# A change to a kernel

A Trainium2 kernel in raw Bass. Each change is traced through the code before it is run; then its result is given, and at the end why.

## The inputs

The reference program's inputs, by name, type and shape:

~~~text
x: float32 [1, 64, 512]
ctx_4096: float32 [1, 6272, 512]
mask_BxSxS2_ff0: float32 [1, 64, 6272]
L0_xattn_wq: float32 [512, 4096]
L0_xattn_wk: float32 [512, 1024]
L0_xattn_wv: float32 [512, 1024]
L0_xattn_wo: float32 [4096, 512]
L0_attn_w1: float32 [512, 512]
L0_attn_w2: float32 [512, 512]
L0_attn_b2: float32 [512]
L0_attn_sparse_mask: float32 [512, 512]
L0_ffn_W_res: float32 [16, 512]
L0_ffn_W_pre: float32 [4, 512]
L0_ffn_W_post: float32 [4, 512]
L0_ffn_H_res_base: float32 [4, 4]
L0_ffn_H_pre_base: float32 [4]
L0_ffn_H_post_base: float32 [4]
L0_ffn_gate: float32 [1]
L0_ffn_W_branch: float32 [128, 128]
~~~

## The kernel

This version passes the check below. Parts that the changes do not touch are left out, as marked.

~~~python
from contextlib import ExitStack
import concourse.bass as bass
from concourse import mybir
F32 = mybir.dt.float32
F32R = mybir.dt.float32r
F16 = mybir.dt.float16
ALU = mybir.AluOpType
ACT = mybir.ActivationFunctionType
AX_X = mybir.AxisListType.X
P = 128
D = 512
DC = D // P
TOK = 64
KEYS = 6272
HQ, HKV, DH = 32, 8, 128
HALF = DH // 2
KT = 7
BK = KT * P
NB = KEYS // BK
HB = BK // 2
UNITS = HKV // 2
QC = HQ // HKV * TOK
VPIECES = 4
SCALE = float(DH) ** -0.5
EPS = 1e-5
RMS_EPS = 1.1920929e-07
NS = 4
SINK = 50
INV_TAU = 10.0
SPREAD_MAX = 57.0
SUM_SCALE = 2.0 ** -41
SPREAD_FLOOR = 80.0
assert NB * BK == KEYS and UNITS == 4
def v_tiles(p):
    return range(2 * p, min(2 * p + 2, KT))
PT_TILES = (range(0, 4), range(4, KT))
LIFT = 32768.0
SC = 2 * DH
STAGED = [p for k in range(HKV) for p in (("wv" if k % 2 else "wk", k // 2), ("wq", 2 * k), ("wq", 2 * k + 1))]
def place_of(n):
    return n if n < 6 else 6 + (n - 6) % 3
def turn_of(n):
    return 1 if n < 6 else (n - 6) // 3 + 1
def halves():
    return slice(0, D // 2), slice(D // 2, D)
def need(eng, sem, value):
    if isinstance(value, int) and value <= 0:
        return
    eng.wait_ge(sem, value)
def perceiver(nc, A):
    with ExitStack() as ctx:
        def sb(name, shape, dt=F32):
            return ctx.enter_context(nc.sbuf_tensor(name, shape, dt))
        def ps(name, shape):
            return ctx.enter_context(nc.psum_tensor(name, shape, F32))
        def sem(name):
            return ctx.enter_context(nc.semaphore(name))
        base = -(-nc.sbuf_base // 32) * 32
        at = [base]
        def region(nbytes):
            here = at[0]
            at[0] += nbytes
            return here
        def place(name, shape, dt, where):
            return nc.alloc_sbuf_tensor_at(name, shape, dt, offset=where)
        R_WK_HI, R_WK_LO, R_WV_HI, R_WV_LO = (region(4 * DC * HKV * DH) for _ in range(4))
        R_CT_HI, R_CT_LO = (region(4 * DC * BK) for _ in range(2))
        R_V = region(4 * 2 * KT * 2 * DH)
        R_S = region(4 * 2 * BK)
        R_PLANES = region(2 * 2 * 2 * BK)
        R_TURNED = region(2 * 2 * KT * QC)
        R_PT = region(4 * 2 * KT * QC)
        R_KT = region(4 * 2 * 2 * BK)
        R_QT = region(4 * 2 * HQ * TOK)
        R_ROPE = region(4 * (3 * BK + 4 * HB))
        R_ACC = region(4 * HKV * QC)
        R_RAW = region(4 * KT * DC * P)
        arena = sb("arena", [P, (at[0] - base) // 4 + 16])
        assert arena is not None
        wk_hi = place("wk_hi", [P, DC, HKV * DH], F32R, R_WK_HI)
        wk_lo = place("wk_lo", [P, DC, HKV * DH], F32R, R_WK_LO)
        wv_hi = place("wv_hi", [P, DC, HKV * DH], F32R, R_WV_HI)
        wv_lo = place("wv_lo", [P, DC, HKV * DH], F32R, R_WV_LO)
        ct_hi = place("ct_hi", [P, DC, BK], F32R, R_CT_HI)
        ct_lo = place("ct_lo", [P, DC, BK], F32R, R_CT_LO)
        v_hi = place("v_hi", [P, KT, 2 * DH], F32R, R_V)
        v_lo = place("v_lo", [P, KT, 2 * DH], F32R, R_V + 4 * KT * 2 * DH)
        scores = place("scores", [P, 2, BK], F32, R_S)
        planes = place("planes", [P, 2, 2, BK], F16, R_PLANES)
        turned = place("turned", [P, 2, 2, KT, P], F16, R_TURNED)
        pt_hi = place("pt_hi", [P, KT, QC], F32R, R_PT)
        pt_lo = place("pt_lo", [P, KT, QC], F32R, R_PT + 4 * KT * QC)
        acc = place("acc", [P, HKV, QC], F32, R_ACC)
        ctx_raw = place("ctx_raw", [P, KT, DC, P], F32, R_RAW)
        STAGE_AT = [R_V, R_V + 4096, R_V + 8192, R_PT, R_PT + 4096, R_PT + 8192, R_RAW, R_RAW + 4096, R_RAW + 8192]
        stage = [place(f"stage{i}", [P, DC, SC], F32, a) for i, a in enumerate(STAGE_AT)]
        wk_f = [place("wk_f_hi", [P, DC, HKV * DH], F32, R_WK_HI), place("wk_f_lo", [P, DC, HKV * DH], F32, R_WK_LO)]
        w1_sb, w2t_sb = (w[:, :, 0:D] for w in wk_f)
        smask_sb, mixw = (w[:, :, D:2 * D] for w in wk_f)
        def both(name, shape, where):
            return place(name, shape, F32, where), place(name + "_lo", shape, F32R, where)
        WO_FIRST = [0, 4, 7, 11, 18, 25, 29, 32]
        WO_PARTS = len(WO_FIRST) - 1
        wo_early = both("wo_early", [P, 7, D], R_RAW)
        wo_wv = both("wo_wv", [P, DC, 2, D], R_WV_HI)
        wo_ct = both("wo_ct", [P, 7, D], R_CT_HI)
        wo_kt = both("wo_kt", [P, 7, D], R_KT)
        wo_rope = both("wo_rope", [P, 4, D], R_ROPE)
        wo_wk = both("wo_wk", [P, DC, 2, D], R_WK_HI)
        wo_raw, wo_lo = ([early[:, 0:4, :], early[:, 4:7, :], wv[:, :, 1, :], ct[:, :, :], kt[:, :, :], rope[:, :, :],
                          wk[:, 0:3, 1, :]]
                         for early, wv, ct, kt, rope, wk in zip(wo_early, wo_wv, wo_ct, wo_kt, wo_rope, wo_wk))
        wo_hi_wv = [place("wo_hi_wv0", [P, DC, 2, D], F32R, R_WV_HI), place("wo_hi_wv1", [P, DC, 2, D], F32R, R_WV_LO)]
        wo_hi_wk = [place("wo_hi_wk0", [P, DC, 2, D], F32R, R_WK_HI), place("wo_hi_wk1", [P, DC, 2, D], F32R, R_WK_LO)]
        wo_hi = [wo_hi_wv[0][:, :, 0, :], wo_hi_wv[1][:, 0:3, 0, :], wo_hi_wv[1][:, :, 1, :],
                 place("wo_hi_ct", [P, 7, D], F32R, R_CT_LO)[:, :, :], place("wo_hi_qt", [P, 7, D], F32R, R_QT)[:, :, :],
                 wo_hi_wk[0][:, :, 0, :], wo_hi_wk[1][:, 0:3, 0, :]]
        ACC2_AT = [R_ACC - 8192 + 2048 * k for k in range(4)] + [R_WV_LO + 3 * 4096, R_QT + 7 * 2048, R_ACC, R_ACC + 2048]
        acc2 = [place(f"acc2_{k}", [P, 4, 2, TOK], F32R, at) for k, at in enumerate(ACC2_AT)]
        assert R_CT_LO == R_CT_HI + 4 * 7 * D and R_ACC - 4 * HKV * QC >= R_ROPE + 4 * 4 * D
        kt_hi = place("kt_hi", [P, 2, BK], F32R, R_KT)
        kt_lo = place("kt_lo", [P, 2, BK], F32R, R_KT + 4 * 2 * BK)
        qt_hi = place("qt_hi", [P, HQ * TOK], F32R, R_QT)
        qt_lo = place("qt_lo", [P, HQ * TOK], F32R, R_QT + 4 * HQ * TOK)
        mask_sb, cos_sb, sin_sb = (place(name, [P, BK], F32, R_ROPE + 4 * k * BK)
                                   for k, name in enumerate(("mask_sb", "cos_sb", "sin_sb")))
        rc = place("rc", [P, 2, HB], F32, R_ROPE + 4 * 3 * BK)
        rs = place("rs", [P, 2, HB], F32, R_ROPE + 4 * (3 * BK + 2 * HB))
        rq = sb("rq", [P, QC])
        rqs = sb("rqs", [P, QC])
        ident = sb("ident", [P, P])
        x_sb = sb("x_sb", [P, D])
        xnT = sb("xnT", [P, DC, TOK])
        qtab = sb("qtab", [P, 2, TOK])
        bnst = sb("bnst", [TOK, 2, 6])
        mv = sb("mv", [TOK, 4])
        n_run = sb("n_run", [P, 2, 16])
# ... lines 138 to 181 left out
        p_kv = [ps(f"p_kv{i}", [P, 512]) for i in range(4)]
        p_o = ps("p_o", [P, 512])
        p_f = ps("p_f", [P, 512])
        x_loaded = sem("x_loaded")
        ident_loaded = sem("ident_loaded")
        qtab_loaded = sem("qtab_loaded")
        tail_loaded = sem("tail_loaded")
        stage_loaded = [sem(f"stage_loaded{i}") for i in range(len(STAGE_AT))]
        ctx_loaded = [sem(f"ctx_loaded{t}") for t in range(KT)]
        rope_loaded = sem("rope_loaded")
        mask_loaded = sem("mask_loaded")
        w12_loaded = sem("w12_loaded")
        smask_loaded = sem("smask_loaded")
        wo_loaded = [sem(f"wo_loaded{i}") for i in range(WO_PARTS)]
        wo_hi_ready = [sem(f"wo_hi_ready{i}") for i in range(WO_PARTS)]
        wo_lo_ready = [sem(f"wo_lo_ready{i}") for i in range(WO_PARTS)]
        acc_hi_ready = sem("acc_hi_ready")
        acc_lo_ready = sem("acc_lo_ready")
        w_hi_ready = sem("w_hi_ready")
        w_lo_ready = sem("w_lo_ready")
        ctx_hi_ready = sem("ctx_hi_ready")
        ctx_lo_ready = sem("ctx_lo_ready")
        q_projected = sem("q_projected")
        q_products = sem("q_products")
        q_rotated = sem("q_rotated")
        q_hi_ready = sem("q_hi_ready")
        q_lo_ready = sem("q_lo_ready")
        k_projected = sem("k_projected")
        v_projected = sem("v_projected")
        k_products = sem("k_products")
        k_rotated = sem("k_rotated")
        k_hi_ready = sem("k_hi_ready")
        k_lo_ready = sem("k_lo_ready")
        v_hi_ready = sem("v_hi_ready")
        v_lo_ready = sem("v_lo_ready")
        scores_ready = sem("scores_ready")
        scores_masked = sem("scores_masked")
        factor_ready = sem("factor_ready")
        probs_ready = sem("probs_ready")
        sums_kept = sem("sums_kept")
        plane_hi_ready = sem("plane_hi_ready")
        planes_ready = sem("planes_ready")
        hi_turned = [sem(f"hi_turned{i}") for i in range(2)]
        lo_turned = [sem(f"lo_turned{i}") for i in range(2)]
        b2_loaded = sem("b2_loaded")
        pt_hi_ready = sem("pt_hi_ready")
        pt_lo_ready = sem("pt_lo_ready")
        pv_done = sem("pv_done")
        factor_spread = sem("factor_spread")
        acc_scaled = sem("acc_scaled")
        acc_added = sem("acc_added")
        acc_cleared = sem("acc_cleared")
        dve_step = sem("dve_step")
        act_step = sem("act_step")
        pool_step = sem("pool_step")
        pe_step = sem("pe_step")
        out_stored = sem("out_stored")
        sk_shifted = sem("sk_shifted")
        sk_exp = sem("sk_exp")
        sk_summed = sem("sk_summed")
        sk_ln = sem("sk_ln")
        sk_state = sem("sk_state")
        sk_linear = sem("sk_linear")
        sk_cleared = sem("sk_cleared")
        kz_ready = sem("kz_ready")
        inv_spread = sem("inv_spread")
        acc_normal = sem("acc_normal")
        PE_XNT = 1
        PE_Y, PE_X1T, PE_Z, PE_XNT3, PE_LOGITS, PE_WIDE, PE_XPT, PE_BR, PE_BASE, PE_OUT = 6, 7, 8, 10, 11, 12, 13, 14, 15, 16
        DVE_VAR, DVE_XN, DVE_XNT = 6, 7, 8
        DVE_MIX = DVE_XNT
        DVE_LINV = DVE_MIX + 2 + 1
        DVE_MIXED = DVE_LINV + 2
        DVE_VAR2, DVE_XN2, DVE_XNT2 = DVE_MIXED + 6, DVE_MIXED + 7, DVE_MIXED + 8
        DVE_Z = DVE_XNT2 + 1
        DVE_VAR3, DVE_XF = DVE_Z + 1 + 6, DVE_Z + 1 + 7
        DVE_SQ, DVE_XNT3, DVE_MS = DVE_XF + 1, DVE_XF + 2, DVE_XF + 3
        DVE_GATE = DVE_MS + 3
        DVE_LG = DVE_GATE + 1
        DVE_SHIFT = DVE_LG + 3
        DVE_SPREAD = DVE_SHIFT + 1
        DVE_HP = DVE_SPREAD + 3
        DVE_FLAG = DVE_HP + 2
        DVE_HG = DVE_FLAG + 1
        DVE_END = DVE_HG + 3 * NS
        ACT_GELU, ACT_GATE, ACT_K, ACT_HP, ACT_GX, ACT_PRE, ACT_XPT, ACT_POST, ACT_YBR, ACT_RES, ACT_END = 1, 3, 4, 5, 6, 7, 8, 9, 10, 11, 12
        POOL_RSTD1, POOL_RSTD2, POOL_RSTD3, POOL_RRMS = 2, 3, 4, 5
        block = ctx.enter_context(nc.Block())
        @block.sync
        def _(sp):
            def load_stage(n):
                kind, i = STAGED[n]
                k, r = divmod(n, 3)
                if 6 <= n < 9:
                    sp.wait_ge(ctx_hi_ready, KT)
                    sp.wait_ge(ctx_lo_ready, KT)
                elif n >= 9 and r == 0:
                    sp.wait_ge(w_hi_ready, k)
# ... lines 280 to 285 left out
            def load_rope(b):
                need(sp, k_products, 16 * b)
                sp.dma_start(cos_sb[:, :], A["cosT"][:, bass.ds(b * BK, BK)]).then_inc(rope_loaded, 16)
                sp.dma_start(sin_sb[:, :], A["sinT"][:, bass.ds(b * BK, BK)]).then_inc(rope_loaded, 16)
            def load_ctx(b, t):
                need(sp, ctx_hi_ready, KT * (b - 1) + t + 1)
                need(sp, ctx_lo_ready, KT * (b - 1) + t + 1)
                sp.dma_start(ctx_raw[:, t, :, :],
                             A["ctxT"][:, bass.ds(b * BK + t * P, P)].rearrange("(c p) n -> p c n", p=P)
                             ).then_inc(ctx_loaded[t], 16)
            def turn_probs(h, i):
                for plane, written, read, done in ((0, plane_hi_ready, pt_hi_ready, hi_turned),
                                                   (1, planes_ready, pt_lo_ready, lo_turned)):
                    sp.wait_ge(written, 2 * h + i + 1)
                    need(sp, read, 2 * (h - 1) + i + 1)
                    sp.dma_start_transpose(turned[:, i, plane, :, :], planes[:, i, plane, :]).then_inc(done[i], 16)
            def load_mask(b):
                need(sp, scores_masked, 16 * b)
                for h in range(2):
                    sp.dma_start(mask_sb[h * TOK:(h + 1) * TOK, :], A["mask"][:, bass.ds(b * BK, BK)]
                                 ).then_inc(mask_loaded, 16)
# ... lines 307 to 313 left out
            load_rope(0)
            for t in range(4, KT):
                load_ctx(0, t)
            sp.dma_start(qtab[:, :, :], A["qrope"]).then_inc(qtab_loaded, 16)
# ... lines 318 to 327 left out
            for h in range(HKV):
# ... lines 329 to 337 left out
                if h == HKV - 3:
                    sp.wait_ge(w_hi_ready, HKV)
                    sp.wait_ge(w_lo_ready, HKV)
                    sp.wait_ge(q_projected, 2 * HKV)
                    for t in range(KT):
                        load_ctx(1, t)
            def sp_block(b):
                for h in range(HKV):
                    if h == HKV - 2:
                        load_rope(b + 1)
                    if h == HKV - 1:
                        load_mask(b + 1)
                    for i in range(2):
                        turn_probs(HKV * b + h, i)
                    for t in range(2 * h, min(2 * h + 2, KT)):
                        load_ctx(b + 1, t)
            for b in range(1, NB - 1):
                sp_block(b)
            def load_wo(i):
                a, z = WO_FIRST[i], WO_FIRST[i + 1]
                sp.dma_start(wo_raw[i], A["wo"][a * P:z * P, :].rearrange("(h p) n -> p h n", p=P)
                             ).then_inc(wo_loaded[i], 16)
            sp.wait_ge(ctx_hi_ready, KT * NB)
            sp.wait_ge(ctx_lo_ready, KT * NB)
            for h in range(HKV):
                if h == HKV - 1:
# ... lines 364 to 392 left out
            sp.wait_ge(out_stored, 16)
        def split_matmul(out, w_hi, w_lo, x_hi, x_lo, start, stop):
            nc.tensor.matmul(out, w_hi, x_hi, start=start, stop=False)
            nc.tensor.matmul(out, w_hi, x_lo, start=False, stop=False)
            return nc.tensor.matmul(out, w_lo, x_hi, start=False, stop=stop)
        def pe_project_k(pe, b, g, i):
            u = UNITS * b + g
            head, half = 2 * g + i // 2, i % 2
            need(pe, v_lo_ready, 4 * (u - 1) + i + 1)
            if i < 2 and g == 0:
                tiles = KT * b + (i + 1) * KT // 2 + 1 - i
                pe.wait_ge(ctx_hi_ready, tiles)
                pe.wait_ge(ctx_lo_ready, tiles)
# ... lines 406 to 408 left out
            for c in range(DC):
                w = slice(head * DH, (head + 1) * DH)
                last = split_matmul(p_kv[i][:, 0:HB], wk_hi[:, c, w], wk_lo[:, c, w],
                                    ct_hi[:, c, cols], ct_lo[:, c, cols], c == 0, c == DC - 1)
            last.then_inc(k_projected, 1)
        def pe_project_v(pe, b, g, i):
            u = UNITS * b + g
            pe.wait_ge(k_products, 4 * u + i + 1)
            if i == 0 and isinstance(b, int) and b == 0:
                pe.wait_ge(w_lo_ready, 2 * g + 2)
            for j, t in enumerate(v_tiles(i)):
                for c in range(DC):
                    k = slice(t * P, (t + 1) * P)
                    w = slice(g * 2 * DH, (g + 1) * 2 * DH)
                    last = split_matmul(p_kv[i][:, j * 2 * DH:(j + 1) * 2 * DH], ct_hi[:, c, k], ct_lo[:, c, k],
                                        wv_hi[:, c, w], wv_lo[:, c, w], c == 0, c == DC - 1)
            last.then_inc(v_projected, 1)
        def pe_project_q(pe, k):
            need(pe, q_products, k)
            for r in range(2):
                n = 3 * k + 1 + r
                pe.wait_ge(stage_loaded[place_of(n)], 16 * turn_of(n))
                for j in range(2):
                    for c in range(DC):
                        last = nc.tensor.matmul(p_f[:, QC + (2 * r + j) * TOK:QC + (2 * r + j + 1) * TOK],
                                                stage[place_of(n)][:, c, j * DH:(j + 1) * DH], xnT[:, c, :],
                                                start=(c == 0), stop=(c == DC - 1))
                last.then_inc(q_projected, 1)
        def pe_scores(pe, b, g, s, i):
            u = UNITS * b + g
            h = 2 * u + s
            if i == 0:
                pe.wait_ge(k_lo_ready, 4 * u + 2 * s + 2)
                if isinstance(b, int) and b == 0:
                    pe.wait_ge(q_lo_ready, 2 * g + s + 1)
            need(pe, scores_masked, 2 * h + i)
            q = slice((2 * g + s) * QC + i * P, (2 * g + s) * QC + (i + 1) * P)
            for f in range(2):
                k = slice(f * HB, (f + 1) * HB)
                last = split_matmul(p_s[:, f, 0:HB], qt_hi[:, q], qt_lo[:, q], kt_hi[:, s, k], kt_lo[:, s, k], True, True)
            last.then_inc(scores_ready, 1)
        def pe_spread(pe, h, s, g, src):
            for i in range(2):
                col = 2 * (2 * g + s) + i
                last = nc.tensor.transpose(p_f[:, i * P:(i + 1) * P], src[:, col:col + 1].to_broadcast([P, P]), ident[:, :])
            last.then_inc(factor_spread, 1)
        def pe_pv(pe, h, s, p, v_count):
            if p == 0:
                pe.wait_ge(pt_hi_ready, 2 * h + 2)
                pe.wait_ge(pt_lo_ready, 2 * h + 2)
                need(pe, acc_added, h)
            pe.wait_ge(v_lo_ready, v_count + 2 * p + 2)
            for t in PT_TILES[p]:
                w = slice(s * DH, (s + 1) * DH)
                last = split_matmul(p_o[:, 0:QC], v_hi[:, t, w], v_lo[:, t, w], pt_hi[:, t, :], pt_lo[:, t, :],
                                    t == 0, t == KT - 1)
            last.then_inc(pv_done, 1)
        def pe_slot(pe, b, g, s, prev=True, last=False):
            u = UNITS * b + g
            h = 2 * u + s
            pg, psn = (g, 0) if s else ((g - 1) % UNITS, 1)
            v_count = 4 * u if s else 4 * (u - 1)
            def fill(i):
                if s == 0:
                    pe_project_v(pe, b, g, i)
                elif g < UNITS - 1:
                    pe_project_k(pe, b, g + 1, i)
                elif not last:
                    pe_project_k(pe, b + 1, 0, i)
                else:
                    pe_mix(pe, i)
            if prev:
                pe.wait_ge(factor_ready, 2 * h)
                need(pe, acc_scaled, h - 1)
                if b == 0:
                    pe.wait_ge(q_products, min(h + 2, HKV))
                pe_spread(pe, h - 1, psn, pg, fac)
            pe_scores(pe, b, g, s, 0)
            fill(0)
            if b == 0 and h + 2 < HKV:
                need(pe, acc_scaled, h)
                pe_project_q(pe, h + 2)
            pe_scores(pe, b, g, s, 1)
            if s == 1:
                fill(1)
            if prev:
                pe_pv(pe, h - 1, psn, 0, v_count)
            fill(1 + s)
            if prev:
                pe_pv(pe, h - 1, psn, 1, v_count)
            for i in range(2 + s, VPIECES):
                if last and (g, s, i) == (UNITS - 1, 1, VPIECES - 1):
                    for k in range(2):
                        pe_inverse(pe, k)
                fill(i)
        def pe_inverse(pe, k):
            if k < 2:
                pe.wait_ge(dve_step, DVE_LINV)
                pe.wait_ge(scores_masked, 16 * NB)
            else:
                pe.wait_ge(acc_normal, k - 1)
            for i in range(4):
                col = 4 * k + i
                last = nc.tensor.transpose(p_s[:, k % 2, i * P:(i + 1) * P],
                                           l_inv[:, col:col + 1].to_broadcast([P, P]), ident[:, :])
            last.then_inc(inv_spread, 1)
        def pe_mix(pe, i):
            if i == 0:
                pe.wait_ge(w12_loaded, 32)
            pe.wait_ge(v_lo_ready, 16 * NB - 3 + i)
            for c in range(DC):
                last = nc.tensor.matmul(p_kv[i][:, :], w1_sb[:, c, i * P:(i + 1) * P], w2t_sb[:, c, :],
                                        start=(c == 0), stop=(c == DC - 1))
            last.then_inc(pe_step, 1)
        @block.tensor
        def _(pe):
            def keep_awake(n):
                for _ in range(n):
                    nc.tensor.transpose(p_s[:, 0, 0:P], ident[:, :], ident[:, :])
            pe.wait_ge(ident_loaded, 16)
            pe.wait_ge(dve_step, DVE_XN)
            for c in range(DC):
                last = nc.tensor.transpose(p_o[:, c * TOK:(c + 1) * TOK], xn[:, c * P:(c + 1) * P], ident[0:TOK, 0:TOK])
            last.then_inc(pe_step, 1)
            for i in range(3):
# ... lines 534 to 537 left out
            pe_project_q(pe, 1)
            def pe_block(b, first=False, last=False):
                for g in range(UNITS):
                    for s in range(2):
                        pe_slot(pe, b, g, s, prev=not (first and g == 0 and s == 0), last=last)
# ... lines 543 to 546 left out
            def project_out(first, end):
                for hq in range(first, end):
# ... lines 549 to 555 left out
                    sums = acc2[hq // 4][:, hq % 4, :, :].rearrange("p s t -> p (s t)")
                    nc.tensor.matmul(p_kv[0][:, :], sums, wo_hi[i][:, hq - WO_FIRST[i], :], start=(hq == 0), stop=False)
                    last = nc.tensor.matmul(p_kv[0][:, :], sums, wo_lo[i][:, hq - WO_FIRST[i], :], start=False,
                                            stop=(hq == HQ - 1))
                return last
# ... lines 561 to 572 left out
            def transpose_rows(src):
                for c in range(DC):
                    last = nc.tensor.transpose(p_f[:, c * TOK:(c + 1) * TOK], src[:, c * P:(c + 1) * P], ident[0:TOK, 0:TOK])
                last.then_inc(pe_step, 1)
            pe.wait_ge(dve_step, DVE_XN2)
            transpose_rows(xn)
            keep_awake(4)
            pe.wait_ge(dve_step, DVE_XNT2)
            for bank, half in zip((p_o, p_kv[2]), halves()):
                for c in range(DC):
                    last = nc.tensor.matmul(bank[0:TOK, 0:D // 2], xnT[:, c, :], mixw[:, c, half], start=(c == 0),
                                            stop=(c == DC - 1))
                last.then_inc(pe_step, 1)
# ... lines 586 to 589 left out
            for c in range(DC):
                last = nc.tensor.matmul(p_o[0:TOK, 0:24], xnT[:, c, :], wf_sb[:, c, :], start=(c == 0), stop=(c == DC - 1))
            last.then_inc(pe_step, 1)
            pe.wait_ge(dve_step, DVE_SPREAD)
            nc.tensor.transpose(p_kv[3][0:1, 0:TOK], zlim[:, 0:1], ident[0:TOK, 0:TOK]).then_inc(pe_step, 1)
            def stream(n):
                return slice(n * P, (n + 1) * P)
            pe.wait_ge(act_step, ACT_PRE)
            for n in range(NS):
                last = nc.tensor.matmul(p_f[:, 0:TOK], xf[:, stream(n)], w_pre[:, n, :], start=(n == 0), stop=(n == NS - 1))
            last.then_inc(pe_step, 1)
            places = ((p_kv[0][0:TOK, 0:3 * P], 0, 3), (p_kv[1][0:TOK, 0:P], 3, NS))
            eye = ident[0:TOK, 0:TOK]
            for out, a, z in places:
                nc.tensor.matmul(out, eye, x2[:, a * P:z * P], start=True, stop=False)
                nc.tensor.matmul(out, eye, t0[:, a * P:z * P], start=False, stop=False)
            pe.wait_ge(act_step, ACT_XPT)
            nc.tensor.matmul(p_kv[2][0:TOK, 0:P], xpT[:, :], wb_sb[:, :], start=True, stop=True).then_inc(pe_step, 1)
            pe.wait_ge(act_step, ACT_YBR)
            for out, a, z in places:
                for n in range(a, z):
                    last = nc.tensor.matmul(out[:, (n - a) * P:(n - a + 1) * P], w_post[:, n, :], ybr[:, :], start=False,
                                            stop=(n == 2))
            last.then_inc(pe_step, 1)
            pe.wait_ge(act_step, ACT_RES)
            for j in range(NS):
                last = nc.tensor.matmul(p_kv[1][0:TOK, 0:P], w_res[:, j, :], xf[:, stream(j)], start=False, stop=(j == NS - 1))
            last.then_inc(pe_step, 1)
        def act_v_hi(act, b, g, i):
            u = UNITS * b + g
            act.wait_ge(v_projected, 4 * u + i + 1)
            need(act, pv_done, 2 * (2 * u - 1) + i // 2 + 1)
            n = len(v_tiles(i)) * 2 * DH
            nc.scalar.activation(v_hi[:, 2 * i:2 * i + len(v_tiles(i)), :].rearrange("p t n -> p (t n)"),
                                 p_kv[i][:, 0:n], ACT.Copy).then_inc(v_hi_ready, 1)
        def act_k_hi(act, b, g, i):
            u = UNITS * b + g
            act.wait_ge(k_rotated, 4 * u + i + 1)
            f = i % 2
            nc.scalar.activation(kt_hi[:, i // 2, f * HB:(f + 1) * HB], rc[:, i % 2, 0:HB], ACT.Copy).then_inc(k_hi_ready, 1)
        def act_pt(act, h, i):
            need(act, pv_done, 2 * h)
            if isinstance(h, int) and h == 0:
                act.wait_ge(q_projected, 4)
            q = slice(i * P, (i + 1) * P)
            for plane, dst, ready, landed in ((0, pt_hi, pt_hi_ready, hi_turned), (1, pt_lo, pt_lo_ready, lo_turned)):
                act.wait_ge(landed[i], 16 * (h + 1))
                nc.scalar.activation(dst[:, :, q], turned[:, i, plane, :, :], ACT.Copy, scale=1.0 / LIFT).then_inc(ready, 1)
        def act_exp(act, b, g, s, i):
            n = 2 * (2 * (UNITS * b + g) + s) + i
            col = 2 * (2 * g + s) + i
            c = slice(col, col + 1)
            act.wait_ge(scores_masked, n + 1)
            nc.scalar.activation(fac[:, c], n_run[:, (b + 1) % 2, c], ACT.Exp, bias=n_run[:, b % 2, c], scale=-1.0
                                 ).then_inc(factor_ready, 1)
            nc.scalar.activation(scores[:, i, :], scores[:, i, :], ACT.Exp, bias=n_run[:, b % 2, c], scale=-1.0,
                                 accum_out=rsum[:, c]).then_inc(probs_ready, 1)
        def act_plane(act, b, g, s, i):
            h = 2 * (UNITS * b + g) + s
            act.wait_ge(probs_ready, 2 * h + i + 1)
            need(act, hi_turned[i], 16 * h)
            nc.scalar.activation(planes[:, i, 0, :], scores[:, i, :], ACT.Copy, scale=LIFT).then_inc(plane_hi_ready, 1)
        def act_wo_hi(act, i):
            act.wait_ge(wo_loaded[i], 16)
            if i < 2:
                act.wait_ge(v_projected, 16 * NB - 8)
            elif i < 4:
                act.wait_ge(v_projected, 16 * NB)
            elif i == 4:
                act.wait_ge(scores_ready, 16 * NB)
            else:
                act.wait_ge(pe_step, PE_XNT + VPIECES)
            nc.scalar.activation(wo_hi[i], wo_raw[i], ACT.Copy).then_inc(wo_hi_ready[i], 1)
        def act_acc_hi(act, k):
            act.wait_ge(acc_normal, k + 1)
            if k == 3:
                act.wait_ge(acc_lo_ready, 2)
            for n in range(2 * k, 2 * k + 2):
                nc.scalar.activation(acc2[n][:, :, 0, :], acc[:, n, :].rearrange("p (r t) -> p r t", t=TOK), ACT.Copy
                                     ).then_inc(acc_hi_ready, 1)
        @block.scalar
        def _(act):
            def w_hi(k):
                n = 3 * k
                act.wait_ge(stage_loaded[place_of(n)], 16 * turn_of(n))
                dst = (wv_hi if k % 2 else wk_hi)[:, :, k // 2 * SC:(k // 2 + 1) * SC]
                nc.scalar.activation(dst, stage[place_of(n)][:, :, :], ACT.Copy).then_inc(w_hi_ready, 1)
            def ctx_hi(b, t):
                act.wait_ge(ctx_loaded[t], 16 * (b + 1))
                need(act, v_projected, 16 * (b - 1) + 13 + t // 2)
                nc.scalar.activation(ct_hi[:, :, t * P:(t + 1) * P], ctx_raw[:, t, :, :], ACT.Copy).then_inc(ctx_hi_ready, 1)
            def q_hi(k):
                act.wait_ge(q_rotated, k + 1)
                nc.scalar.activation(qt_hi[:, k * QC:(k + 1) * QC], rq[:, :], ACT.Copy).then_inc(q_hi_ready, 1)
            w_hi(0)
            for t in range(KT):
# ... lines 686 to 691 left out
            q_hi(1)
            def act_slot(b, g, s, prev=True, last=False):
                h = 2 * (UNITS * b + g) + s
                def keys(i):
                    if g < UNITS - 1:
                        act_k_hi(act, b, g + 1, i)
                    elif not last:
                        act_k_hi(act, b + 1, 0, i)
                def split_ctx(at, *tiles):
                    if (g, s) == (UNITS - 1, at) and not last:
                        for t in tiles:
                            ctx_hi(b + 1, t)
# ... lines 704 to 728 left out
                else:
# ... lines 730 to 740 left out
                    if last and g == 1:
                        act_wo_hi(act, 0)
            def act_block(b, first=False, last=False):
                for g in range(UNITS):
                    for s in range(2):
                        act_slot(b, g, s, prev=not (first and g == 0 and s == 0), last=last)
# ... lines 747 to 768 left out
            def diagonals(dst, weights):
                for n in range(NS):
                    last = nc.scalar.activation(dst[:, n, :], ident[0:TOK, 0:TOK], ACT.Copy, scale=weights[:, n:n + 1])
                last.then_inc(act_step, 1)
# ... lines 773 to 797 left out
        def _(pool):
            def w_lo(k):
                n = 3 * k
                cols = slice(k // 2 * SC, (k // 2 + 1) * SC)
                hi, lo = (wv_hi, wv_lo) if k % 2 else (wk_hi, wk_lo)
                pool.wait_ge(stage_loaded[place_of(n)], 16 * turn_of(n))
                pool.wait_ge(w_hi_ready, k + 1)
                nc.gpsimd.tensor_tensor(lo[:, :, cols], stage[place_of(n)][:, :, :], hi[:, :, cols].bitcast(F32),
                                        ALU.subtract).then_inc(w_lo_ready, 1)
            def rotate_q(k):
                pool.wait_ge(q_products, k + 1)
                nc.gpsimd.tensor_tensor(rq[:, :], rq[:, :], rqs[:, :], ALU.add).then_inc(q_rotated, 1)
                pool.wait_ge(q_rotated, k + 1)
                pool.wait_ge(q_hi_ready, k + 1)
                cols = slice(k * QC, (k + 1) * QC)
                nc.gpsimd.tensor_tensor(qt_lo[:, cols], rq[:, :], qt_hi[:, cols].bitcast(F32), ALU.subtract
                                        ).then_inc(q_lo_ready, 1)
            def rotate(b, g, i):
                u = UNITS * b + g
                pool.wait_ge(k_products, 4 * u + i + 1)
                nc.gpsimd.tensor_tensor(rc[:, i % 2, 0:HB], rc[:, i % 2, 0:HB], rs[:, i % 2, 0:HB], ALU.add
                                        ).then_inc(k_rotated, 1)
                pool.wait_ge(k_rotated, 4 * u + i + 1)
                pool.wait_ge(k_hi_ready, 4 * u + i + 1)
                f = slice((i % 2) * HB, (i % 2 + 1) * HB)
                nc.gpsimd.tensor_tensor(kt_lo[:, i // 2, f], rc[:, i % 2, 0:HB], kt_hi[:, i // 2, f].bitcast(F32),
                                        ALU.subtract).then_inc(k_lo_ready, 1)
# ... lines 825 to 836 left out
            def wo_low(i):
                pool.wait_ge(wo_hi_ready[i], 1)
                nc.gpsimd.tensor_tensor(wo_lo[i], wo_raw[i], wo_hi[i].bitcast(F32), ALU.subtract).then_inc(wo_lo_ready[i], 1)
# ... lines 840 to 865 left out
        def _(dve):
            count = [0]
            def step(ins, expect=None, wait=True):
                count[0] += 1
                ins.then_inc(dve_step, 1)
                if wait:
                    dve.wait_ge(dve_step, count[0])
                assert expect is None or expect == count[0], (expect, count[0])
            def half_stats(src, k, half):
                step(nc.vector.bn_stats(bnst[:, k, :], src[:, half]))
            def layer_stats(var_at):
                step(nc.vector.bn_aggr(mv[:, 0:2], bnst[:, :, :]))
                step(nc.vector.tensor_scalar(mv[:, 1:2], mv[:, 1:2], EPS, None, ALU.add), var_at)
            def normalise(dst, src, pool_at, at):
                dve.wait_ge(pool_step, pool_at)
                step(nc.vector.tensor_scalar(dst[:, :], src[:, :], mv[:, 0:1], mv[:, 2:3], ALU.subtract, ALU.mult), at)
            def ctx_lo(b, t):
                dve.wait_ge(ctx_hi_ready, KT * b + t + 1)
                dve.wait_ge(ctx_loaded[t], 16 * (b + 1))
                k = slice(t * P, (t + 1) * P)
                nc.vector.tensor_tensor(ct_lo[:, :, k], ctx_raw[:, t, :, :], ct_hi[:, :, k].bitcast(F32), ALU.subtract
                                        ).then_inc(ctx_lo_ready, 1)
            def q_rope(k):
# ... lines 889 to 892 left out
                def heads(x):
                    return x.rearrange("p (h t) -> p h t", t=TOK)
                for dst, frm, tab in ((rq, slice(0, P), 0), (rqs, slice(0, HALF), 1), (rqs, slice(HALF, P), 1)):
                    src = frm if tab == 0 else slice(HALF - frm.start, P + HALF - frm.stop)
                    last = nc.vector.tensor_tensor(heads(dst[frm, :]), heads(p_f[src, QC:2 * QC]),
                                                   qtab[src, tab:tab + 1, :].to_broadcast([frm.stop - frm.start, 4, TOK]),
                                                   ALU.mult)
                last.then_inc(q_products, 1)
            def k_rope(b, g, i):
                u = UNITS * b + g
                dve.wait_ge(k_projected, 4 * u + i + 1)
                need(dve, k_lo_ready, 4 * u + i - 1)
                if i == 0 and g == 0:
                    dve.wait_ge(rope_loaded, 32 * (b + 1))
                f = slice((i % 2) * HB, (i % 2 + 1) * HB)
                src = p_kv[i]
                nc.vector.tensor_tensor(rc[:, i % 2, 0:HB], src[:, 0:HB], cos_sb[:, f], ALU.mult)
                nc.vector.tensor_tensor(rs[0:HALF, i % 2, 0:HB], src[HALF:P, 0:HB], sin_sb[HALF:P, f], ALU.mult)
                nc.vector.tensor_tensor(rs[HALF:P, i % 2, 0:HB], src[0:HALF, 0:HB], sin_sb[0:HALF, f], ALU.mult)\
                    .then_inc(k_products, 1)
            def v_low(b, g, i):
                u = UNITS * b + g
                dve.wait_ge(v_hi_ready, 4 * u + i + 1)
                n = len(v_tiles(i))
                tiles = slice(2 * i, 2 * i + n)
                nc.vector.tensor_tensor(v_lo[:, tiles, :].rearrange("p t n -> p (t n)"), p_kv[i][:, 0:n * 2 * DH],
                                        v_hi[:, tiles, :].bitcast(F32).rearrange("p t n -> p (t n)"), ALU.subtract
                                        ).then_inc(v_lo_ready, 1)
            def plane_low(b, g, s, i):
                h = 2 * (UNITS * b + g) + s
                dve.wait_ge(plane_hi_ready, 2 * h + i + 1)
                need(dve, lo_turned[i], 16 * h)
                nc.vector.scalar_tensor_tensor(out=planes[:, i, 1, :], in0=scores[:, i, :], scalar=LIFT,
                                               in1=planes[:, i, 0, :], op0=ALU.mult, op1=ALU.subtract
                                               ).then_inc(planes_ready, 1)
            def mask_scores(b, g, s, i):
                h = 2 * (UNITS * b + g) + s
                n = 2 * h + i
                col = 2 * (2 * g + s) + i
                c = slice(col, col + 1)
                dve.wait_ge(scores_ready, n + 1)
                if i == 0:
                    if g == 0 and s == 0:
                        dve.wait_ge(mask_loaded, 32 * (b + 1))
                    need(dve, scores_masked, 2 * h)
                need(dve, planes_ready, 2 * (h - 1) + i + 1)
                nc.vector.tensor_tensor_reduce(out=scores[:, i, :].rearrange("p (f n) -> p f n", f=2),
                                               in0=p_s[:, :, 0:HB], in1=mask_sb[:, :].rearrange("p (f n) -> p f n", f=2),
                                               scale=-1.0, scalar=n_run[:, (b + 1) % 2, c], op0=ALU.add, op1=ALU.min,
                                               accum_out=n_run[:, b % 2, c]).then_inc(scores_masked, 1)
            def keep_sums(h, g, s):
                dve.wait_ge(probs_ready, 2 * h + 2)
                dve.wait_ge(factor_ready, 2 * h + 2)
                need(dve, sums_kept, 2 * h)
                for i in range(2):
                    c = slice(2 * (2 * g + s) + i, 2 * (2 * g + s) + i + 1)
                    nc.vector.scalar_tensor_tensor(out=l_run[:, c], in0=l_run[:, c], scalar=fac[:, c], in1=rsum[:, c],
                                                   op0=ALU.mult, op1=ALU.add).then_inc(sums_kept, 1)
            def acc_scale(h, head):
                dve.wait_ge(factor_spread, h + 1)
                need(dve, acc_added, h)
                nc.vector.tensor_tensor(acc[:, head, :], acc[:, head, :], p_f[:, 0:QC], ALU.mult).then_inc(acc_scaled, 1)
            def acc_add(h, head):
                dve.wait_ge(pv_done, 2 * h + 2)
                dve.wait_ge(acc_scaled, h + 1)
                nc.vector.tensor_tensor(acc[:, head, :], acc[:, head, :], p_o[:, 0:QC], ALU.add).then_inc(acc_added, 1)
            for x in (*kz, sq):
                nc.vector.memset(x[:, :, :].rearrange("p i j -> p (i j)"), 0.0).then_inc(sk_cleared, 1)
            dve.wait_ge(sk_cleared, 3)
            nc.vector.memset(sq[:, :, 7], SUM_SCALE).then_inc(sk_cleared, 1)
            step(nc.vector.memset(n_run[:, 1, :], 3.0e38), wait=False)
            step(nc.vector.memset(l_run[:, :], 0.0), wait=False)
            nc.vector.memset(acc[:, :, :].rearrange("p h n -> p (h n)"), 0.0).then_inc(acc_cleared, 1)
            dve.wait_ge(x_loaded, 16)
            for k, half in enumerate(halves()):
                half_stats(x_sb[0:TOK, :], k, half)
            layer_stats(DVE_VAR)
            normalise(xn, x_sb[0:TOK, :], POOL_RSTD1, DVE_XN)
            for t in range(4):
                ctx_lo(0, t)
            dve.wait_ge(pe_step, PE_XNT)
            step(nc.vector.tensor_copy(xnT[:, :, :].rearrange("p c n -> p (c n)"), p_o[:, 0:DC * TOK]), DVE_XNT)
            for t in range(4, KT):
                ctx_lo(0, t)
            k_rope(0, 0, 0)
            k_rope(0, 0, 1)
            k_rope(0, 0, 2)
            q_rope(0)
            k_rope(0, 0, 3)
            q_rope(1)
            dve.wait_ge(acc_cleared, 1)
            def wo_low(i):
                dve.wait_ge(wo_hi_ready[i], 1)
                nc.vector.tensor_tensor(wo_lo[i], wo_raw[i], wo_hi[i].bitcast(F32), ALU.subtract).then_inc(wo_lo_ready[i], 1)
            def acc_normalise(k):
                dve.wait_ge(inv_spread, k + 1)
                dve.wait_ge(acc_added, min(8 * (NB - 1) + 2 * k + 2, 8 * NB))
                nc.vector.tensor_tensor(acc[:, 2 * k:2 * k + 2, :], acc[:, 2 * k:2 * k + 2, :],
                                        p_s[:, k % 2, :].rearrange("p (h n) -> p h n", h=2), ALU.mult).then_inc(acc_normal, 1)
            def acc_low(k):
                for n in range(2 * k, 2 * k + 2):
                    dve.wait_ge(acc_hi_ready, n + 1)
                    nc.vector.tensor_tensor(acc2[n][:, :, 1, :], acc[:, n, :].rearrange("p (r t) -> p r t", t=TOK),
                                            acc2[n][:, :, 0, :].bitcast(F32), ALU.subtract).then_inc(acc_lo_ready, 1)
            def dve_slot(b, g, s, prev=True, last=False):
                h = 2 * (UNITS * b + g) + s
                ph = (2 * g + s - 1) % HKV
                def fill(i):
                    if s == 0:
                        v_low(b, g, i)
                    elif g < UNITS - 1:
                        k_rope(b, g + 1, i)
                    elif not last:
                        k_rope(b + 1, 0, i)
                    else:
                        dve.wait_ge(pe_step, PE_XNT + i + 1)
                        if i == 0:
                            dve.wait_ge(smask_loaded, 16)
                        step(nc.vector.tensor_tensor(mixw[:, i, :], p_kv[i][:, :], smask_sb[:, i, :], ALU.mult))
                def split_ctx(at, *tiles):
                    if (g, s) == (UNITS - 1, at) and not last:
                        for t in tiles:
                            ctx_lo(b + 1, t)
# ... lines 1016 to 1047 left out
                else:
                    fill(2)
                    acc_add(h - 1, ph)
                    if last and g == UNITS - 1:
# ... lines 1052 to 1055 left out
                        fill(3)
            def dve_block(b, first=False, last=False):
                for g in range(UNITS):
                    for s in range(2):
                        dve_slot(b, g, s, prev=not (first and g == 0 and s == 0), last=last)
# ... lines 1061 to 1076 left out
            dve.wait_ge(x_loaded, 32)
            step(nc.vector.tensor_tensor(t0[:, :], p_kv[0][TOK:P, :], x_sb[TOK:P, :], ALU.add))
            step(nc.vector.tensor_tensor(x1[:, :], p_kv[0][0:TOK, :], t0[:, :], ALU.add))
            for k, half in enumerate(halves()):
                half_stats(x1, k, half)
# ... lines 1082 to 1086 left out
            for k, half in enumerate(halves()):
                dve.wait_ge(pe_step, PE_Z + k)
                step(nc.vector.tensor_tensor(t0[:, half], (p_o, p_kv[2])[k][0:TOK, 0:D // 2], b2_sb[:, half], ALU.add),
                     DVE_Z + k, wait=False)
            for k, half in enumerate(halves()):
                dve.wait_ge(act_step, ACT_GELU + k)
                step(nc.vector.tensor_tensor(x2[:, half], x2[:, half], x1[:, half], ALU.add))
                half_stats(x2, k, half)
            layer_stats(DVE_VAR3)
            normalise(xf, x2, POOL_RSTD3, DVE_XF)
            step(nc.vector.tensor_tensor_reduce(out=t0[:, :], in0=xf[:, :], in1=xf[:, :], scale=1.0, scalar=0.0,
                                                op0=ALU.mult, op1=ALU.add, accum_out=mv[:, 0:1]), DVE_SQ, wait=False)
            dve.wait_ge(pe_step, PE_XNT3)
            step(nc.vector.tensor_copy(xnT[:, :, :].rearrange("p c n -> p (c n)"), p_f[:, 0:DC * TOK]), DVE_XNT3,
                 wait=False)
            dve.wait_ge(dve_step, DVE_SQ)
            step(nc.vector.tensor_scalar(mv[:, 1:2], mv[:, 0:1], 1.0 / D, RMS_EPS, ALU.mult, ALU.add), DVE_MS)
            dve.wait_ge(act_step, ACT_GATE)
            step(nc.vector.tensor_scalar(gg[:, 1:2], gg[:, 0:1], 1.0, None, ALU.add))
            step(nc.vector.reciprocal(gg[:, 2:3], gg[:, 1:2]))
            step(nc.vector.tensor_tensor(gg[:, 3:4], gg[:, 0:1], gg[:, 2:3], ALU.mult), DVE_GATE)
            dve.wait_ge(pe_step, PE_LOGITS)
            dve.wait_ge(pool_step, POOL_RRMS)
            step(nc.vector.scalar_tensor_tensor(out=lg[:, :], in0=p_o[0:TOK, 0:24], scalar=mv[:, 2:3], in1=hb_sb[:, :],
                                                op0=ALU.mult, op1=ALU.add), DVE_LG)
            def fours(x):
                return x.rearrange("p (k n) -> p k n", n=4)
# ... lines 1114 to 1116 left out
            step(nc.vector.tensor_scalar(sh[:, 0:16], sh[:, 0:16], -SPREAD_FLOOR / INV_TAU, None, ALU.max), DVE_SHIFT,
                 wait=False)
            dve.wait_ge(dve_step, DVE_SHIFT)
            step(nc.vector.tensor_reduce(zlim[:, 0:1], sh[:, 0:16], AX_X, ALU.min), DVE_SPREAD, wait=False)
            def rows_of(x, order):
                return x[:, :].rearrange(f"p (i j) -> p {order}", j=NS)
            def inner(x):
                return x[:, :].unsqueeze(1).to_broadcast([TOK, NS, NS])
            def outer(x):
                return x[:, :].unsqueeze(2).to_broadcast([TOK, NS, NS])
            HALVES = (("i j", vv, uu), ("j i", uu, vv))
            def flat(x):
                return x[:, :, :].rearrange("p i j -> p (i j)")
            def sink_scan(r):
                nc.vector.tensor_tensor_scan(flat(sx), flat(sq), flat(kz[r]), 0.0, ALU.mult, ALU.add).then_inc(sk_linear, 1)
            def sink_quotients():
                def to_rows(n):
                    return sx[:, n:n + NS - 1, 7].unsqueeze(1).to_broadcast([TOK, NS, NS - 1])
                nc.vector.tensor_copy(sq[:, :, 2:7:2], to_rows(1)).then_inc(sk_linear, 1)
                nc.vector.reciprocal(sq[:, :, 1:7:2], to_rows(0)).then_inc(sk_linear, 1)
            def sink_weigh(r):
                nc.vector.tensor_tensor(rows_of(tt, "i j"), rows_of(kk, HALVES[r][0]), inner(HALVES[r][1]), ALU.mult
                                        ).then_inc(sk_linear, 1)
            def sink_sum(src):
                nc.vector.tensor_reduce(sums[:, :], rows_of(src, "i j"), AX_X, ALU.add).then_inc(sk_linear, 1)
            dve.wait_ge(act_step, ACT_K)
            nc.vector.tensor_reduce(sx[:, :, 7], rows_of(kk, "i j"), AX_X, ALU.add).then_inc(sk_linear, 1)
            dve.wait_ge(act_step, ACT_HP)
            step(nc.vector.tensor_reduce(hsum[:, 0:2], fours(hp[:, :]), AX_X, ALU.add), wait=False)
            dve.wait_ge(sk_linear, 1)
            sink_quotients()
            dve.wait_ge(dve_step, DVE_HP - 2)
            step(nc.vector.reciprocal(hsum[:, 2:4], hsum[:, 0:2]), wait=False)
            dve.wait_ge(kz_ready, 1)
            dve.wait_ge(sk_linear, 3)
            sink_scan(1)
            dve.wait_ge(dve_step, DVE_HP - 1)
            step(nc.vector.tensor_tensor(fours(hp[:, :]), fours(hp[:, :]), hsum[:, 2:4].unsqueeze(2).to_broadcast([TOK, 2, 4]),
                                         ALU.mult), DVE_HP, wait=False)
            dve.wait_ge(sk_linear, 4)
            sink_quotients()
# ... lines 1158 to 1179 left out
            with dve.If(again == 1):
# ... lines 1181 to 1184 left out
                with dve.Fori(0, SINK) as it:
                    for r, (order, other, mine) in enumerate(HALVES):
                        done = 8 * it + 4 * r + 2
                        dve.wait_ge(sk_state, done)
                        nc.vector.tensor_tensor(t_in, rows_of(zz, order), inner(other), ALU.add).then_inc(sk_state, 1)
                        dve.wait_ge(sk_state, done + 1)
                        nc.vector.tensor_reduce(mx4[:, :], t_in, AX_X, ALU.max).then_inc(sk_state, 1)
                        dve.wait_ge(sk_state, done + 2)
                        nc.vector.tensor_tensor(t_in, t_in, outer(mx4), ALU.subtract).then_inc(sk_shifted, 1)
                        dve.wait_ge(sk_exp, 2 * it + r + 1)
                        nc.vector.tensor_reduce(sm4[:, :], e_in, AX_X, ALU.add).then_inc(sk_summed, 1)
                        dve.wait_ge(sk_ln, 2 * it + r + 1)
                        nc.vector.tensor_tensor(mine[:, :], lns[:, :], mx4[:, :], ALU.add).then_inc(sk_state, 1)
                        dve.wait_ge(sk_state, done + 3)
                        nc.vector.tensor_scalar(mine[:, :], mine[:, :], -1.0, None, ALU.mult).then_inc(sk_state, 1)
                dve.wait_ge(sk_state, 8 * SINK + 2)
                nc.vector.tensor_tensor(t_in, rows_of(zz, "i j"), inner(vv), ALU.add).then_inc(sk_state, 1)
                dve.wait_ge(sk_state, 8 * SINK + 3)
                nc.vector.tensor_tensor(t_in, t_in, outer(uu), ALU.add).then_inc(sk_shifted, 1)
                dve.wait_ge(sk_exp, 2 * SINK + 1)
            step(nc.vector.tensor_scalar(hg[:, :], hres[:, :], gg[:, 2:3], None, ALU.mult), DVE_HG)
            dve.wait_ge(pe_step, PE_BASE)
            for j in range(NS):
                for i in range(NS - 1):
# ... lines 1209 to 1211 left out
                    step(nc.vector.scalar_tensor_tensor(out=o, in0=xf[:, j * P:(j + 1) * P],
                                                        scalar=hg[:, NS * i + j:NS * i + j + 1],
                                                        in1=o if j else p_kv[0][0:TOK, i * P:(i + 1) * P], op0=ALU.mult, op1=ALU.add), wait=False)
            assert count[0] == DVE_END, (count[0], DVE_END)
def rope_tables():
    import numpy as np
    inv = (np.float32(1.0) / np.power(np.float32(10000.0), np.arange(0, DH, 2, dtype=np.float32) / np.float32(DH))).astype(np.float32)
    ang = (np.arange(KEYS, dtype=np.float32)[:, None] * inv[None, :]).astype(np.float64)
    return np.cos(ang).astype(np.float32), np.sin(ang).astype(np.float32)
def kernel(x, ctx_4096, mask_BxSxS2_ff0, L0_xattn_wq, L0_xattn_wk, L0_xattn_wv, L0_xattn_wo, L0_attn_w1, L0_attn_w2,
# ... lines 1222 to 1245 left out
    A = {k: nc.dram_tensor(f"in_{k}", v.shape, mybir.dt.from_np(v.dtype), kind="ExternalInput").ap()
         for k, v in arrays.items()}
    A["out"] = nc.dram_tensor("out_x", (TOK, D), F32, kind="ExternalOutput").ap()
# ... lines 1249 to 1252 left out
~~~

## The check

Each version is built for the chip and then run in the instruction-level simulator with its race detector on. The run must end, and the outputs must be finite and agree with the reference within bounds. A version can fail by a data race, a semaphore race, a deadlock, NaN or inf, wrong values, a read of memory that it has not written, or a refusal by the build. The simulator fills memory that was never written with NaN and refuses most reads of bytes that still belong to an earlier tile.

## Change 1, to the kernel above

~~~diff
--- before.py
+++ after.py
@@ -88,8 +88,8 @@
         scores = place("scores", [P, 2, BK], F32, R_S)
         planes = place("planes", [P, 2, 2, BK], F16, R_PLANES)
         turned = place("turned", [P, 2, 2, KT, P], F16, R_TURNED)
-        pt_hi = place("pt_hi", [P, KT, QC], F32R, R_PT)
-        pt_lo = place("pt_lo", [P, KT, QC], F32R, R_PT + 4 * KT * QC)
+        pt_both = place("pt_both", [P, 2, KT, QC], F32R, R_PT)
+        pt_hi, pt_lo = pt_both[:, 0, :, :], pt_both[:, 1, :, :]
         acc = place("acc", [P, HKV, QC], F32, R_ACC)
         ctx_raw = place("ctx_raw", [P, KT, DC, P], F32, R_RAW)
         STAGE_AT = [R_V, R_V + 4096, R_V + 8192, R_PT, R_PT + 4096, R_PT + 8192, R_RAW, R_RAW + 4096, R_RAW + 8192]
@@ -229,6 +229,7 @@
         pv_done = sem("pv_done")
         factor_spread = sem("factor_spread")
         acc_scaled = sem("acc_scaled")
+        low_added = sem("low_added")
         acc_added = sem("acc_added")
         acc_cleared = sem("acc_cleared")
         dve_step = sem("dve_step")
@@ -460,8 +461,8 @@
             pe.wait_ge(v_lo_ready, v_count + 2 * p + 2)
             for t in PT_TILES[p]:
                 w = slice(s * DH, (s + 1) * DH)
-                last = split_matmul(p_o[:, 0:QC], v_hi[:, t, w], v_lo[:, t, w], pt_hi[:, t, :], pt_lo[:, t, :],
-                                    t == 0, t == KT - 1)
+                nc.tensor.matmul(p_o[:, :], v_hi[:, t, w], pt_both[:, :, t, :], start=(t == 0), stop=False)
+                last = nc.tensor.matmul(p_o[:, 0:QC], v_lo[:, t, w], pt_hi[:, t, :], start=False, stop=(t == KT - 1))
             last.then_inc(pv_done, 1)
         def pe_slot(pe, b, g, s, prev=True, last=False):
             u = UNITS * b + g
@@ -955,6 +956,8 @@
             def acc_add(h, head):
                 dve.wait_ge(pv_done, 2 * h + 2)
                 dve.wait_ge(acc_scaled, h + 1)
+                nc.vector.tensor_tensor(acc[:, head, :], acc[:, head, :], p_o[:, QC:2 * QC], ALU.add).then_inc(low_added, 1)
+                dve.wait_ge(low_added, h + 1)
                 nc.vector.tensor_tensor(acc[:, head, :], acc[:, head, :], p_o[:, 0:QC], ALU.add).then_inc(acc_added, 1)
             for x in (*kz, sq):
                 nc.vector.memset(x[:, :, :].rearrange("p i j -> p (i j)"), 0.0).then_inc(sk_cleared, 1)
~~~

### Trace

1. The hunks in order.
 - Hunk 1: `pt_hi`, `pt_lo` become views of one F32R tensor `pt_both` [P, 2, KT, QC] at `R_PT`.
 - Hunk 2: new semaphore `low_added`.
 - Hunk 3: `pe_pv` replaces three 256-column matmuls per tile by one 512-column matmul into all of bank `p_o` and one 256-column matmul into `p_o[:, 0:QC]`.
 - Hunk 4: `acc_add` adds `p_o[:, QC:2 * QC]` first, waits `low_added`, then adds `p_o[:, 0:QC]`.

2. Addresses. QC = 32 // 8 * 64 = 256 and KT = 7, so one plane is 4·7·256 = 7168 bytes and both are 14336, exactly `region(4 * 2 * KT * QC)`. Plane 1 starts at `R_PT + 7168`, the old `pt_lo` offset. The stage overlays see the same bytes.

3. Who writes `pt_both` before its first read? `act_pt` writes `dst[:, :, q]` with `dst` being either view; for i = 0, 1 the slices are 0:128 and 128:256, so each plane is covered. `pe_pv` at p = 0 waits for `pt_hi_ready` and `pt_lo_ready` at 2h+2. For h = 0 both must reach 2, for a middle h = 20 it is 42, for the last h = 55 it is 112. Both planes are therefore complete before the wide matmul. Rewriting is held by `need(act, pv_done, 2 * h)`; the views keep dtype F32R, so the ACT output dtype is unchanged.

4. Is the wide operand legal? `pt_both[:, :, t, :]` takes partitions from dim 0, then two runs of 256 elements at a step of 1792: 512 moving elements, stationary `v_hi[:, t, w]` 128 columns. The output is 512 fp32 = 2048 bytes, one bank; the Trainium skill on TensorE gives 128×512 moving for all dtypes. The output AP is [P, 512] while the moving AP is [P, 2, 256]; element order agrees (plane 0 to columns 0:256, plane 1 to 256:512). Whether the builder insists on equal ranks is not shown; the element counts match.

5. Accumulation. At t = 0 the wide matmul has `start=True`; the Trainium skill on PSUM says this clears the bank's bits and overwrites the written elements, so both halves begin fresh. Then `v_lo·pt_hi` with `start=False` adds into columns 0:256, whose bits are set. Tiles 1..6 add to both halves, with tiles 0..3 in p = 0 and 4..6 in p = 1. Does the upper half lacking a `stop=True` matter? Per that page `last_mm` behaves as 0x0; the data is there.

6. Arithmetic. The lower half is hi·hi + lo·hi, the upper half is hi·lo; these are the same three products as `split_matmul`. Adding both halves to `acc` gives the same sum, apart from rounding order.

7. Are the reads of `p_o` ordered after PE? `dve.wait_ge(pv_done, 2 * h + 2)` precedes both adds. `then_inc(pv_done, 1)` sits on the last issued matmul, and that skill page says matmuls start and complete in program order, so the wide matmul has landed too.

8. Can PE overwrite the upper half while it is read? The next `pe_pv` waits `acc_added` h. `acc_added` is incremented by the second add, which starts only after `low_added` reaches h+1, hence after the first read ended. The order holds for h = 1 (needs 1) through h = 55 (needs 55).

9. The two adds are a read-after-write on `acc[:, head, :]` on VectorE, where program order alone would not suffice. `dve.wait_ge(low_added, h + 1)` closes it. One increment per call with h rising from 0 makes the count exactly h+1: 1, 21, 56 for h = 0, 20, 55. No other increment exists. The wait value uses the same expression form as in the neighbouring `acc_scaled` wait.

10. Among the other uses of `acc`, `acc_scale` waits `acc_added` h, and `acc_normalise` waits `acc_added`; both follow both adds of the calls they wait for. Each add has one PSUM input, `p_o`, and one SBUF input, which VectorE allows.

11. Other users of `p_o` columns 256:512: the xn transposes use 0:256, and the tail matmuls use 0:256 and 0:24. Nothing printed keeps data in the upper half. Parts of `act_slot` and `dve_slot` are left out, yet the changed functions carry their own waits.

12. Deadlock: `low_added` is incremented by an instruction immediately before its waiter on the same queue, with no further dependency, so no cycle appears.

13. Weighing: no fault follows from the printed lines. The riskiest access is the second read of `acc` in `acc_add`, closed by `dve.wait_ge(low_added, h + 1)`; the residual doubt is the rank difference in step 4. The forecast is a pass.

Verdict before the run: it passes the check (chance of passing: 87 in 100).

### Result

The version passed the check. It also gave the right result on a Trainium2 chip.

## Why change 1 passed

A near version read memory that it had not written, or went out of bounds:

~~~text
RuntimeError: Attempt to read data for sbuf tensor pt_both_55 (id: 13) accessed memory that's potentially conflicting with
  - pt_hi_61 (line 65, 
~~~

From that version to this one:

~~~diff
--- before.py
+++ after.py
@@ -84,5 +84,4 @@
         ct_hi = place("ct_hi", [P, DC, BK], F32R, R_CT_HI)
         ct_lo = place("ct_lo", [P, DC, BK], F32R, R_CT_LO)
-        pt_both = place("pt_both", [P, 2, KT, QC], F32R, R_PT)
         v_hi = place("v_hi", [P, KT, 2 * DH], F32R, R_V)
         v_lo = place("v_lo", [P, KT, 2 * DH], F32R, R_V + 4 * KT * 2 * DH)
@@ -90,6 +89,6 @@
         planes = place("planes", [P, 2, 2, BK], F16, R_PLANES)
         turned = place("turned", [P, 2, 2, KT, P], F16, R_TURNED)
-        pt_hi = place("pt_hi", [P, KT, QC], F32R, R_PT)
-        pt_lo = place("pt_lo", [P, KT, QC], F32R, R_PT + 4 * KT * QC)
+        pt_both = place("pt_both", [P, 2, KT, QC], F32R, R_PT)
+        pt_hi, pt_lo = pt_both[:, 0, :, :], pt_both[:, 1, :, :]
         acc = place("acc", [P, HKV, QC], F32, R_ACC)
         ctx_raw = place("ctx_raw", [P, KT, DC, P], F32, R_RAW)
~~~

The easiest place to break is the name under which the probability bytes are read. The wide matmul reads `pt_both[:, :, t, :]`, while `act_pt` writes through `pt_hi` and `pt_lo`. Here `pt_hi, pt_lo = pt_both[:, 0, :, :], pt_both[:, 1, :, :]` makes the writers' destinations views of the tensor that is read, so reader and writer share one tensor.

The near version placed `pt_both`, `pt_hi` and `pt_lo` as three tensors over the same bytes at `R_PT`. Its message refuses a read of `pt_both_55` because the memory is potentially conflicting with `pt_hi_61`: the bytes belonged to another tile. The rule comes from the message and the stated check, not from a skill page. The read is likely that of the wide matmul; the message does not name the instruction.

The other risk is the two adds on `acc[:, head, :]`. The Trainium skill on VectorE says same-engine order does not make a read-after-write safe; `dve.wait_ge(low_added, h + 1)` closes it. The upper half of `p_o` is held until `acc_added`, which the second add raises after that wait. The products are unchanged: hi·hi plus lo·hi below, hi·lo above.

The trace in hindsight. The forecast was right. Step 3 decided it: it asked who writes `pt_both` before its first read and found both views covered, which is the point on which the near version fails; step 1 had recorded that they are views. Steps 7 to 9 close the `p_o` and `acc` orders, and their counts hold: 8 heads times 7 blocks give h up to 55, `low_added` 56. The result settles the doubt in step 4 over a [P, 2, 256] operand against a [P, 512] output, and the missing `stop=True` of the upper half in step 5. Step 11 rested partly on left-out lines for other users of `p_o`.

To carry over. When an operand is widened to span two buffers that lie side by side, check that the writers' names are views of the tensor now read, and not separate tensors placed over the same bytes. Check also that a second accumulate on VectorE into the same bytes is ordered after the first by a wait or an explicit drain.
